# Split high/low down projection for expert 0, with its weight and hidden splits spread over the scalar, Pool and vector engines

A Trainium2 kernel in raw Bass, reviewed for correctness before it was run.

## The reference

~~~python
import numpy as np
import jax
import jax.numpy as jnp
def _softmax(x, axis=-1):
    return jax.nn.softmax(x, axis=axis)
def _gelu(x):
    return jax.nn.gelu(x, approximate=True)
def _silu(x):
    return jax.nn.silu(x)
def _sigmoid(x):
    return jax.nn.sigmoid(x)
def _layernorm(x, axis=-1, eps=1e-05):
    m = jnp.mean(x, axis=axis, keepdims=True)
    v = jnp.var(x, axis=axis, keepdims=True)
    return (x - m) / jnp.sqrt(v + eps)
def _scatter_add(tgt, idx, src, axis=0):
    return tgt.at[idx].add(src)
def _segment_sum(src, seg, n):
    return jax.ops.segment_sum(src, seg, n)
kernel_name = 'mk_vit_tower_d1_tok_img1024_r4_061dac'
def setup_inputs(seed: int=0):
    np.random.seed(seed)
    _w = jnp.asarray
    def _rec_inputs():
        import jax
        import jax.numpy as jnp
        _rk = jax.random.key(seed)
        x = -0.00016672 + 0.999947 * jax.random.normal(jax.random.fold_in(_rk, 1), (32, 3, 96, 96), jnp.float32)
        return x
    x = _rec_inputs()
    def _L0_tok_setup():
        import jax, jax.numpy as jnp
        import numpy as np
        PATCH = 16
        def _patchify(x, p):
            B, C, H, W = x.shape
            nh, nw = (H // p, W // p)
            x = x.reshape(B, C, nh, p, nw, p)
            x = x.transpose(0, 2, 4, 1, 3, 5)
            return x.reshape(B, nh * nw, C * p * p)
        key = jax.random.key(seed)
        k1, k2, k3, k4, k5 = jax.random.split(key, 5)
        B, C, H = (64, 3, 96)
        d_model = 256
        p = PATCH
        num_patches = (H // p) ** 2
        in_dim = p * p * C
        x = jax.random.normal(k1, (B, C, H, H), dtype=jnp.float32)
        bound = 1.0 / np.sqrt(in_dim)
        W = jax.random.uniform(k2, (d_model, in_dim), dtype=jnp.float32, minval=-bound, maxval=bound)
        b = jax.random.uniform(k3, (d_model,), dtype=jnp.float32, minval=-bound, maxval=bound)
        cls_token = jax.random.normal(k4, (1, 1, d_model), dtype=jnp.float32)
        pos_enc = jax.random.normal(k5, (1, num_patches + 1, d_model), dtype=jnp.float32)
        return {'x': x, 'W': W, 'b': b, 'cls_token': cls_token, 'pos_enc': pos_enc}
    _L0_tok_all = _L0_tok_setup()
    _L0_tok_in = {k: v for k, v in _L0_tok_all.items() if k in ('W', 'b', 'cls_token', 'pos_enc')}
    del _L0_tok_all
    def _L0_attn_setup():
        import jax, jax.numpy as jnp
        import numpy as np
        D_MODEL = 256
        RANK = 64
        INIT_ALPHA = 0.5
        key = jax.random.key(seed)
        ks = jax.random.split(key, 12)
        D, R = (D_MODEL, RANK)
        s = 0.02
        return {'x': jax.random.normal(ks[0], (4, 512, D), dtype=jnp.float32), 'Wq': jax.random.normal(ks[1], (D, D), dtype=jnp.float32) * s, 'Wk': jax.random.normal(ks[2], (D, D), dtype=jnp.float32) * s, 'Wo': jax.random.normal(ks[3], (D, D), dtype=jnp.float32) * s, 'U_b': jax.random.normal(ks[4], (D, R), dtype=jnp.float32) * s, 'V_b': jax.random.normal(ks[5], (D, R), dtype=jnp.float32) * s, 'W_b': jax.random.normal(ks[6], (D, R), dtype=jnp.float32) * s, 'bias_b': jnp.zeros((D,), dtype=jnp.float32), 'U_t': jax.random.normal(ks[7], (D, R), dtype=jnp.float32) * s, 'V_t': jax.random.normal(ks[8], (D, R), dtype=jnp.float32) * s, 'W_t': jax.random.normal(ks[9], (D, R), dtype=jnp.float32) * s, 'X_t': jax.random.normal(ks[10], (D, R), dtype=jnp.float32) * s, 'bias_t': jnp.zeros((D,), dtype=jnp.float32), 'alpha': jnp.asarray(INIT_ALPHA, dtype=jnp.float32)}
    _L0_attn_all = _L0_attn_setup()
    _L0_attn_in = {k: v for k, v in _L0_attn_all.items() if k in ('Wq', 'Wk', 'Wo', 'U_b', 'V_b', 'W_b', 'bias_b', 'U_t', 'V_t', 'W_t', 'X_t', 'bias_t', 'alpha')}
    del _L0_attn_all
    def _L0_ffn_setup():
        import jax, jax.numpy as jnp
        import numpy as np
        B, T, D, F_FF, E, TOP_K = (8, 512, 256, 1024, 8, 2)
        CAP_FACTOR = 1.25
        key = jax.random.key(seed)
        ks = jax.random.split(key, 7)
        s = 0.02
        return {'x': jax.random.normal(ks[0], (B, T, D), dtype=jnp.float32), 'w_router': jax.random.normal(ks[1], (D, E), dtype=jnp.float32) * s, 'b_router': jnp.zeros((E,), dtype=jnp.float32), 'w1': jax.random.normal(ks[2], (E, D, F_FF), dtype=jnp.float32) * s, 'b1': jnp.zeros((E, F_FF), dtype=jnp.float32), 'w2': jax.random.normal(ks[3], (E, F_FF, D), dtype=jnp.float32) * s, 'b2': jnp.zeros((E, D), dtype=jnp.float32)}
    _L0_ffn_all = _L0_ffn_setup()
    _L0_ffn_in = {k: v for k, v in _L0_ffn_all.items() if k in ('w_router', 'b_router', 'w1', 'b1', 'w2', 'b2')}
    del _L0_ffn_all
    return {'x': x, 'L0_tok_W': _L0_tok_in['W'], 'L0_tok_b': _L0_tok_in['b'], 'L0_tok_cls_token': _L0_tok_in['cls_token'], 'L0_tok_pos_enc': _L0_tok_in['pos_enc'], 'L0_attn_Wq': _L0_attn_in['Wq'], 'L0_attn_Wk': _L0_attn_in['Wk'], 'L0_attn_Wo': _L0_attn_in['Wo'], 'L0_attn_U_b': _L0_attn_in['U_b'], 'L0_attn_V_b': _L0_attn_in['V_b'], 'L0_attn_W_b': _L0_attn_in['W_b'], 'L0_attn_bias_b': _L0_attn_in['bias_b'], 'L0_attn_U_t': _L0_attn_in['U_t'], 'L0_attn_V_t': _L0_attn_in['V_t'], 'L0_attn_W_t': _L0_attn_in['W_t'], 'L0_attn_X_t': _L0_attn_in['X_t'], 'L0_attn_bias_t': _L0_attn_in['bias_t'], 'L0_attn_alpha': _L0_attn_in['alpha'], 'L0_ffn_w_router': _L0_ffn_in['w_router'], 'L0_ffn_b_router': _L0_ffn_in['b_router'], 'L0_ffn_w1': _L0_ffn_in['w1'], 'L0_ffn_b1': _L0_ffn_in['b1'], 'L0_ffn_w2': _L0_ffn_in['w2'], 'L0_ffn_b2': _L0_ffn_in['b2']}
def reference(x, L0_tok_W, L0_tok_b, L0_tok_cls_token, L0_tok_pos_enc, L0_attn_Wq, L0_attn_Wk, L0_attn_Wo, L0_attn_U_b, L0_attn_V_b, L0_attn_W_b, L0_attn_bias_b, L0_attn_U_t, L0_attn_V_t, L0_attn_W_t, L0_attn_X_t, L0_attn_bias_t, L0_attn_alpha, L0_ffn_w_router, L0_ffn_b_router, L0_ffn_w1, L0_ffn_b1, L0_ffn_w2, L0_ffn_b2):
    import jax
    import jax.numpy as jnp
    def _L0_tok_ref(x, W, b, cls_token, pos_enc):
        import jax, jax.numpy as jnp
        import numpy as np
        PATCH = 16
        def _patchify(x, p):
            B, C, H, W = x.shape
            nh, nw = (H // p, W // p)
            x = x.reshape(B, C, nh, p, nw, p)
            x = x.transpose(0, 2, 4, 1, 3, 5)
            return x.reshape(B, nh * nw, C * p * p)
        B = x.shape[0]
        patches = _patchify(x, PATCH)
        proj = jnp.einsum('bnf,df->bnd', patches, W) + b
        cls = jnp.broadcast_to(cls_token, (B, 1, cls_token.shape[-1]))
        out = jnp.concatenate([cls, proj], axis=1) + pos_enc
        return out
    def _L0_attn_ref(x, Wq, Wk, Wo, U_b, V_b, W_b, bias_b, U_t, V_t, W_t, X_t, bias_t, alpha):
        import jax, jax.numpy as jnp
        import numpy as np
        D_MODEL = 256
        RANK = 64
        INIT_ALPHA = 0.5
        B, T, D = x.shape
        Q = x @ Wq.T
        K = x @ Wk.T
        counts = jnp.arange(1, T + 1, dtype=x.dtype)[None, :, None]
        Z = jnp.cumsum(x, axis=1) / counts
        a_b = Q @ V_b
        c_b = jnp.cumsum(K @ W_b, axis=1)
        bil = a_b * c_b @ U_b.T
        a_t = Q @ V_t
        c_t = jnp.cumsum(K @ W_t, axis=1)
        z_t = Z @ X_t
        tri = a_t * z_t * c_t @ U_t.T
        out = (bil + alpha * tri) / counts + (bias_b + alpha * bias_t)
        return out @ Wo.T
    def _L0_ffn_ref(x, w_router, b_router, w1, b1, w2, b2):
        import jax, jax.numpy as jnp
        import numpy as np
        B, T, D, F_FF, E, TOP_K = (8, 512, 256, 1024, 8, 2)
        CAP_FACTOR = 1.25
        b, t, d = x.shape
        n = b * t
        e = w_router.shape[1]
        xf = x.reshape(n, d)
        logits = xf.astype(jnp.float32) @ w_router + b_router
        gates = jax.nn.softmax(logits, axis=-1)
        topv, topi = jax.lax.top_k(gates, TOP_K)
        cap = max(1, int(CAP_FACTOR * n / e))
        e_flat = topi.reshape(-1)
        g_flat = topv.reshape(-1)
        tok = jnp.repeat(jnp.arange(n), TOP_K)
        onehot = jax.nn.one_hot(e_flat, e, dtype=jnp.int32)
        pos = jnp.cumsum(onehot, axis=0)[jnp.arange(n * TOP_K), e_flat] - 1
        keep = pos < cap
        posc = jnp.minimum(pos, cap - 1)
        buf = jnp.zeros((e, cap, d), x.dtype).at[e_flat, posc].add(jnp.where(keep[:, None], xf[tok], 0.0))
        h = jax.nn.gelu(jnp.einsum('ecd,edf->ecf', buf, w1) + b1[:, None, :], approximate=False)
        out = jnp.einsum('ecf,efd->ecd', h, w2) + b2[:, None, :]
        og = out[e_flat, posc]
        w = jnp.where(keep, g_flat, 0.0).astype(x.dtype)
        y = jnp.zeros((n, d), x.dtype).at[tok].add(w[:, None] * og)
        ws = jnp.zeros((n,), x.dtype).at[tok].add(w)
        y = jnp.where((ws > 0.0)[:, None], y / jnp.maximum(ws, 1e-06)[:, None], y)
        return y.reshape(b, t, d)
    h = _L0_tok_ref(x, L0_tok_W, L0_tok_b, L0_tok_cls_token, L0_tok_pos_enc)
    h = h + _L0_attn_ref(_layernorm(h, axis=-1), L0_attn_Wq, L0_attn_Wk, L0_attn_Wo, L0_attn_U_b, L0_attn_V_b, L0_attn_W_b, L0_attn_bias_b, L0_attn_U_t, L0_attn_V_t, L0_attn_W_t, L0_attn_X_t, L0_attn_bias_t, L0_attn_alpha)
    h = h + _L0_ffn_ref(_layernorm(h, axis=-1), L0_ffn_w_router, L0_ffn_b_router, L0_ffn_w1, L0_ffn_b1, L0_ffn_w2, L0_ffn_b2)
    return h
_drawn_inputs = setup_inputs
def setup_inputs(seed=0):
    import zlib
    import numpy as np
    out = dict(_drawn_inputs(seed))
    spreads = {'L0_attn_bias_b': (0.0, 0.8),
     'L0_attn_bias_t': (0.0, 2.0),
     'L0_ffn_b_router': (0.0, 0.587),
     'L0_ffn_b1': (0.0, 2.0),
     'L0_ffn_b2': (0.0, 0.8)}
    factors = {'L0_attn_Wq': 8.0,
     'L0_attn_Wk': 8.0,
     'L0_attn_U_b': 8.0,
     'L0_attn_V_b': 8.0,
     'L0_attn_W_b': 8.0,
     'L0_attn_U_t': 8.0,
     'L0_attn_V_t': 8.0,
     'L0_attn_W_t': 8.0,
     'L0_attn_X_t': 8.0,
     'L0_ffn_w_router': 3.625,
     'L0_ffn_w1': 5.353,
     'L0_ffn_w2': 3.592}
    for name, (base, spread) in spreads.items():
        noise = np.random.default_rng([zlib.crc32(name.encode()), seed]).standard_normal(out[name].shape)
        drawn = base * np.exp(spread * noise) if base else spread * noise
        out[name] = jnp.asarray(drawn.astype(out[name].dtype))
    for name, factor in factors.items():
        out[name] = (out[name] * factor).astype(out[name].dtype)
    return out
~~~

## The kernel before

This version passed the check below.

Parts that the change does not touch are left out, as marked.

~~~python
import concourse.bass as bass
from concourse import mybir
from contextlib import ExitStack
import numpy as np
B, CH, IMG, PATCH = 32, 3, 96, 16
NP_ = IMG // PATCH
T = NP_ * NP_ + 1
N = B * T
D = 256
KD = D // 128
R = 64
NE, F = 8, 1024
KF = F // 128
CAP = max(1, int(1.25 * N / NE))
SLOT_TILES = 2
PAIRS = KF // 2
SL = CAP + CAP % 2
ST = 96
SIZES = [min(ST, SL - s * ST) for s in range(SLOT_TILES)]
TB = 3
TT = TB * T
NT = -(-N // TT)
LAST = N - (NT - 1) * TT
KP = CH * PATCH * PATCH // 128
GROUPS = [(0, 3), (3, 3), (6, 3), (9, 2)]
KEEP_WARM = 3
WARM_UP = 6
CHOICES = [(0, 6), (6, 5)]
PATCHES = [(t0 * TB, min(B, (t0 + n) * TB)) for t0, n in GROUPS]
NP2 = T - 1
FIRST = PATCHES[0][1] * NP2
PIECES = [(0, 1), (1, 3), (3, KP)]
SPLIT = (1, 2)
PARTED = (0,)
GROUP = GROUPS[0][1] * TT
EVEN = GROUP + GROUP % 2
EPS = 1e-5
VECS = T + 4
FLOOR = -87.5
SC = NE * SLOT_TILES
PARTS = 3
EVEN_ROWS = 16
NOWHERE = 1000.0
# ... lines 44 to 46 left out
C_ID, C_SCALE, C_NEG, C_IOTA, C_IDS, C_TRASH, C_EPS = layout(128, T, TT, SL + 1, 2 * NT, SC, 1)
A_WQ, A_WK, A_WO, A_V, A_W, A_U, A_X = layout(KD * D, KD * D, KD * D, *(4 * [KD * 2 * R]))
# ... lines 49 to 62 left out
def even_runs(rows):
    whole = rows // EVEN_ROWS * EVEN_ROWS
    return [(0, whole), (whole, rows)] if whole < rows else [(0, rows)]
def blocks(a):
    return a.reshape(-1, 128, a.shape[-1]).transpose(1, 0, 2).reshape(128, -1)
def vit_block(nc, first, patches, const, vectors, attn, w1, w2, b2_rows, xrows, out):
    f32r = mybir.dt.float32r
    f32, bf16, i32, u32 = mybir.dt.float32, mybir.dt.bfloat16, mybir.dt.int32, mybir.dt.uint32
    ALU, ACT, AX = mybir.AluOpType, mybir.ActivationFunctionType, mybir.AxisListType
    with ExitStack() as ctx:
        def sb(name, shape, dt=f32):
            return ctx.enter_context(nc.sbuf_tensor(name, shape, dt))
        def sem(name):
            return ctx.enter_context(nc.semaphore(name))
# ... lines 77 to 179 left out
        ps = ctx.enter_context(nc.psum_tensor("ps", [128, 8 * 512], f32))
        def bank(b):
            return ps[:, b * 512:(b + 1) * 512]
        ID_BANK, WEIGHT_BANK = 5, 6
        DOWN_BANKS = (4, 7)
# ... lines 185 to 206 left out
        w1_in = [sem(f"w1_in{q}") for q in range(2)]
        w2_in = [sem(f"w2_in{q}") for q in range(2)]
        onehot_ready, picked = sem("onehot_ready"), sem("picked")
        marks_ready, ids_looked, src_ready, dst_ready = (
            sem(n) for n in ("marks_ready", "ids_looked", "src_ready", "dst_ready"))
        gathered = [sem(f"gathered{q}") for q in range(2)]
        in_turned, buf_ready, half_ready = sem("in_turned"), sem("buf_ready"), sem("half_ready")
        up_done, hid_ready, down_done, out_t_ready = (
            sem(n) for n in ("up_done", "hid_ready", "down_done", "out_t_ready"))
        out_turned, out_s_ready = sem("out_turned"), sem("out_s_ready")
        logits_read, biases_ready = sem("logits_read"), sem("biases_ready")
        slots_known = sem("slots_known")
        w2_high, w2_split = sem("w2_high"), sem("w2_split")
        hid_high, hid_split, low_read = sem("hid_high"), sem("hid_split"), sem("low_read")
        prepared = sem("prepared")
        last_b2_in = sem("last_b2_in")
        A, B_, C, E = range(len(GROUPS))
        UNITS = [("proj", A, 0), ("mac", 0, 1), ("uw", 0, 2), ("proj", B_, 3), ("norm1", A, 0), ("proj", C, 2),
                 ("norm1", B_, 3), ("xn_t", A, 0), ("proj", E, 1), ("zc", A, 3), ("norm1", C, 2), ("norm1", E, 0),
                 ("xn_t", B_, 1), ("a", A, 3), ("zc", B_, 1), ("y", A, 3), ("xn_t", C, 2), ("a", B_, 1),
                 ("norm2", A, 3), ("xn_t", E, 1), ("y", B_, 2), ("zc", C, 1), ("norm2", B_, 2), ("zc", E, 1),
                 ("a", C, 0), ("a", E, 1), ("y", C, 3), ("y", E, 1), ("norm2", C, 1), ("slots", 0, 3),
                 ("norm2", E, 0), ("slots", 1, 2)]
        PLACE = {(kind, n): u for u, (kind, n, _) in enumerate(UNITS)}
        PICK_SLOT = 3
        DVE_ORDER = [("proj", A), ("uw", 0), ("stats1", A), ("rstd1", A), ("proj", B_), ("stats1", B_), ("rstd1", B_),
                     ("proj", C), ("xn_low", A), ("proj", E), ("sums", A), ("stats1", C), ("stats1", E), ("rstd1", C),
                     ("prod", A), ("sums", B_), ("add_up", A), ("rstd1", E), ("prod", B_), ("stats2", A), ("rstd2", A),
                     ("add_up", B_), ("sums", C), ("stats2", B_), ("sums", E), ("prod", C), ("rstd2", B_), ("prod", E),
# ... lines 236 to 238 left out
        ACT_ORDER = [("mac", 0), ("root1", A), ("m_high", 0), ("norm1", A), ("root1", B_), ("xn_high", A), ("norm1", B_),
# ... lines 240 to 242 left out
        LAST_READ = {"proj": "proj", "uw": "uw", "zc": "sums", "a": "prod", "y": "add_up", "slots": "count",
# ... lines 244 to 250 left out
        READS = [last_read(kind, n) for kind, n, _ in UNITS]
        DVE_READS = [step for step in DVE_ORDER if step in READS]
        ACT_READS = [step for step in ACT_ORDER if step in READS]
        def drained(eng, kind, n):
            step = last_read(kind, n)
            if step in DVE_READS:
                eng.wait_ge(dve_drained, DVE_READS.index(step) + 1)
            else:
                eng.wait_ge(act_drained, ACT_READS.index(step) + 1)
        def nth(order, kinds, step):
            return [s for s in order if s[0] in kinds].index(step) + 1
# ... lines 262 to 267 left out
        def filled(eng, kind, n):
            eng.wait_ge(psum_filled, PLACE[kind, n] + 1)
            return slots_at(n) if kind == "slots" else slot(kind, n)
        def rows_of(t):
# ... lines 272 to 287 left out
        def _(sp):
# ... lines 289 to 300 left out
            def load_w2(e, q):
                sp.dma_start(w2_s[q], w2[e].rearrange("(k p) d -> p k d", p=128)).then_inc(w2_in[q], 16)
            for e in range(2):
                if e == 1:
                    sp.wait_ge(psum_filled, PLACE["proj", len(GROUPS) - 1] + 1)
                load_w1(e, e)
                load_w2(e, e)
# ... lines 308 to 326 left out
            with sp.Fori(0, NE // 2 - 1) as i:
                for q in range(2):
                    e = 2 * i + q + 2
                    sp.wait_ge(up_done, (e - 1) * PAIRS)
                    load_w1(e, q)
                    sp.wait_ge(down_done, (e - 1) * KD)
                    load_w2(e, q)
            sp.wait_ge(added, NE * 16 * SLOT_TILES)
        @block.gpsimd
        def _(pool):
            pool.memset(mean_mat[:, :], 1.0 / D).then_inc(pool_set, 1)
            pool.memset(zeros[:, :], 0.0).then_inc(pool_set, 1)
            pool.memset(u_scale[:, :], 1.0).then_inc(pool_set, 1)
            pool.memset(ones[:, :], 1.0).then_inc(pool_set, 1)
            pool.memset(logit[:, NT - 1:NT], 0.0).then_inc(pool_set, 1)
            def by_image(ap):
                return ap.rearrange("p (b t) -> p b t", t=T)
            images = by_image(same_image[:, :])
            pool.memset(images[:, :, 0:1], 0.0).then_inc(pool_set, 1)
            pool.memset(images[:, :, 1:T], 1.0).then_inc(pool_set, 1)
            def per_image(rows, n):
                return scale[rows].rearrange("p (b t) -> p b t", b=1).broadcast_to((128 - R, n, T))
            pool.wait_ge(const_in, 16)
            pool.tensor_copy(by_image(z_s[0:R, :]), per_image(slice(0, R), B)).then_inc(pool_step, 1)
            for m, factor in enumerate((m_a, m_c, xt_pad)):
                pool.wait_ge(m_high, m + 1)
                pool.tensor_tensor(m_l[:, m], factor[:, :, :], m_h[:, m], ALU.subtract).then_inc(m_split, 1)
            pool_steps = 1
            for n in (A, B_, C):
                c0, c1 = group_cols(n)
                pool.wait_ge(z_summed, nth(DVE_ORDER, ("sums",), ("sums", n)))
                pool.tensor_tensor(by_image(z_s[R:, c0:c1]), by_image(z_s[R:, c0:c1]),
                                   per_image(slice(R, 128), (c1 - c0) // T), ALU.mult).then_inc(pool_step, 1)
                pool_steps += 1
                pool.wait_ge(pool_step, pool_steps)
                drained(pool, "zc", n)
                pool.tensor_tensor(prod[:, c0:c1], prod[:, c0:c1], z_s[:, c0:c1], ALU.mult).then_inc(scaled, 1)
            def gather(e, q):
                if e > SLOT_TILES:
                    pool.wait_ge(in_turned, e - 2)
                for s in range(SLOT_TILES):
                    c = e * SLOT_TILES + s
                    pool.indirect_dma_start(
                        out=rows_in[q][0:SIZES[s], s, :], out_offset=None, in_=xrows[:, :],
                        in_offset=bass.IndirectOffsetOnAxis(ap=src_row[0:SIZES[s], c:c + 1], axis=0),
                    ).then_inc(gathered[q], 16)
            def add_out(e, q):
                if e == 0:
                    pool.wait_ge(out_stored, 16 * (len(SIZES) + len(GROUPS) * len(even_runs(TT)) + len(even_runs(LAST))))
                else:
                    pool.wait_ge(added, e * 16 * SLOT_TILES)
                pool.sem_inc(out_free, 1)
                for s in range(SLOT_TILES):
                    if s == 0 or e == NE - 1:
                        pool.wait_ge(out_s_ready, e + s + 1)
                    c = e * SLOT_TILES + s
                    pool.indirect_dma_start(
# ... lines 384 to 386 left out
            for g, (t0, n) in enumerate(GROUPS):
                pool.wait_ge(rows_stored[g], 16 * (len(even_runs(TT)) + (t0 + n == NT) * len(even_runs(LAST))))
            pool.wait_ge(src_ready, 1)
            gather(1, 1)
            gather(2, 0)
            pool.wait_ge(dst_ready, 1)
            for e in range(1, NE):
                add_out(e - 1, (e - 1) % 2)
# ... lines 395 to 398 left out
        def _(act):
            def copy(dst, src):
                return act.activation(dst, src, ACT.Copy)
            def take_roots(kind, g):
# ... lines 403 to 430 left out
            for i, (a, b) in enumerate(PIECES):
                act.wait_ge(first_in[i], 16)
                copy(tok_h[:, a:b], tok_wt[:, a:b]).then_inc(tok_high, 1)
            def patches_high(g):
                act.wait_ge(patch_in[g], 16)
                for k in range(KP):
                    if g != SPLIT[0] and k < KP - 1:
                        act.wait_ge(patch_used, (SPLIT.index(g) - 1) * (KP - 1) + k + 1)
                    elif g != SPLIT[0]:
                        act.wait_ge(psum_filled, PLACE["proj", g - 1] + 1)
                    copy(patch_h[:, k], raw_patches(g)[:, k]).then_inc(patch_high, 1)
            patches_high(SPLIT[0])
            for kind, n in ACT_ORDER:
                if kind == "mac":
                    p = filled(act, kind, n)
                    copy(m_a[:, :, :], p[:, 0:256].rearrange("p (k r) -> p k r", k=KD))
                    copy(m_c[:, :, :], p[:, 256:512].rearrange("p (k r) -> p k r", k=KD)).then_inc(act_drained, 1)
                    patches_high(SPLIT[1])
                    act.wait_ge(const_in, 16)
                elif kind in ("root1", "root2"):
                    take_roots(kind, n)
                elif kind == "m_high":
                    drained(act, "mac", 0)
                    for m, factor in enumerate((m_a, m_c, xt_pad)):
                        copy(m_h[:, m], factor[:, :, :]).then_inc(m_high, 1)
                elif kind == "norm1":
                    act.wait_ge(stats1_ready, nth(DVE_ORDER, ("rstd1",), ("rstd1", n)))
                    normalise(slot("norm1", n), n, 0).then_inc(act_drained, 1)
                elif kind == "xn_high":
                    p = filled(act, "xn_t", n).rearrange("p (k s) -> p k s", k=KD)
                    w = group_width(n)
                    copy(xn_h[:, :, 0:w], p[:, :, 0:w]).then_inc(xn_high, 1)
                elif kind == "xn_copy":
                    p = filled(act, "xn_t", n).rearrange("p (k s) -> p k s", k=KD)
                    w = group_width(n)
                    copy(xn_t[n % 2][:, :, 0:w], p[:, :, 0:w]).then_inc(act_drained, 1)
                elif kind == "norm2":
                    rows2(n)
                    keep2(n)
                elif kind == "rows2":
                    rows2(n)
                elif kind == "keep2":
                    keep2(n)
            act.wait_ge(below_ready, 1)
            act.activation(expd[:, :, :], below[:, :, :], ACT.Exp).then_inc(exp_ready, 1)
            act.activation(idle[:, :], eps_col[0:1], ACT.Gelu)
            def hidden(e, q, pair):
                if pair == 0:
                    act.wait_ge(biases_ready, e + 1)
                act.wait_ge(up_done, e * PAIRS + pair + 1)
                for f in (2 * pair, 2 * pair + 1):
                    ins = act.activation(hid[:, f, :], bank(pair)[:, (f % 2) * SL:(f % 2 + 1) * SL], ACT.Gelu,
                                         bias=b1_cur[q][:, f:f + 1])
                ins.then_inc(hid_ready, 1)
            def split_w2_high(e, q):
                act.wait_ge(w2_in[q], 8 * (e - q) + 16)
                for pair in range(PAIRS):
                    f = slice(2 * pair, 2 * pair + 2)
                    copy(w2_h[q][:, f], w2_s[q][:, f]).then_inc(w2_high, 1)
            def read_low(e):
                for k in range(KD):
                    act.wait_ge(down_done, e * KD + k + 1)
                    copy(out_low[:, k], bank(DOWN_BANKS[k])[:, SL:2 * SL]).then_inc(low_read, 1)
            def weigh(e, q):
                act.wait_ge(out_turned, e + 1)
                act.wait_ge(coef_ready, e + 1)
                act.wait_ge(out_free, e + 1)
                for s, size in enumerate(SIZES):
                    ins = act.activation(out_s[q][0:size, s, :], bank(6)[0:size, s * D:(s + 1) * D], ACT.Copy,
                                         scale=coef_cur[q][0:size, s:s + 1])
                ins.then_inc(out_s_ready, 1)
            act.wait_ge(picked, 1)
            copy(buf_t[0][:, 1:], pick_slot[:, 1:]).then_inc(half_ready, 1)
            for pair in range(PAIRS):
                hidden(0, 0, pair)
            split_w2_high(1, 1)
            with act.Fori(0, NE // 2 - 1) as i:
                for j in range(2):
                    e = 2 * i + 1 + j
                    hidden(e, 1 - j, 0)
                    weigh(e - 1, j)
                    for pair in range(1, PAIRS):
                        hidden(e, 1 - j, pair)
                    split_w2_high(e + 1, j)
                    read_low(e)
            hidden(NE - 1, 1, 0)
            weigh(NE - 2, 0)
            for pair in range(1, PAIRS):
                hidden(NE - 1, 1, pair)
        @block.vector
        def _(dve):
# ... lines 522 to 564 left out
            for i, (a, b) in enumerate(PIECES):
                dve.wait_ge(tok_high, i + 1)
                dve.tensor_tensor(tok_l[:, a:b], tok_wt[:, a:b], tok_h[:, a:b], ALU.subtract).then_inc(tok_split, 1)
            def patches_low(g):
                for k in range(KP):
                    dve.wait_ge(patch_high, SPLIT.index(g) * KP + k + 1)
                    dve.tensor_tensor(patch_l[:, k], raw_patches(g)[:, k], patch_h[:, k], ALU.subtract
                                      ).then_inc(patch_split, 1)
# ... lines 573 to 575 left out
            def choose(g):
# ... lines 577 to 579 left out
                top1 = largest[:, ts].rearrange("p (t a) -> p t a", a=1).broadcast_to((TT, n, NE))
                dve.wait_ge(stats2_ready, nth(DVE_ORDER, ("rstd2",), ("rstd2", (B_, E)[g])))
                step(dve.tensor_tensor(logit[:, ts], logit[:, ts],
                                       b_router_s.rearrange("p (a e) -> p a e", a=1).broadcast_to((TT, n, NE)), ALU.add))
# ... lines 584 to 591 left out
                step(dve.tensor_tensor(is_one[:, ts], grid(iota_slot[:, 0:NE], n, 2, NE), spread(which[:, ts, 0:2], n, NE),
                                       ALU.is_equal))
                dve.tensor_tensor(chosen[:, ts], is_one[:, ts, 0], is_one[:, ts, 1], ALU.add).then_inc(chosen_ready, 1)
            def add_up(n):
                c0, c1 = group_cols(n)
# ... lines 597 to 617 left out
            def know(g):
                ts = slice(CHOICES[g][0], sum(CHOICES[g]))
                drained(dve, "slots", g)
                dve.tensor_reduce(slot_of[:, ts], by_expert[:, ts], AX.X, ALU.add).then_inc(slots_known, 1)
                dve.wait_ge(slots_known, g + 1)
            def running_sums(n):
# ... lines 624 to 630 left out
            def multiply(n):
# ... lines 632 to 639 left out
                else:
                    dve.wait_ge(scaled, (A, B_, C).index(n) + 1)
                p = filled(dve, "a", n)
                dve.tensor_tensor(prod[:, c0:c1], p[:, 0:c1 - c0], prod[:, c0:c1], ALU.mult).then_inc(dve_drained, 1)
            for kind, n in DVE_ORDER:
# ... lines 645 to 666 left out
                elif kind == "xn_low":
                    w = group_width(n)
                    p = filled(dve, "xn_t", n).rearrange("p (k s) -> p k s", k=KD)[:, :, 0:w]
                    dve.wait_ge(xn_high, PARTED.index(n) + 1)
                    dve.tensor_tensor(xn_l[:, :, 0:w], p, xn_h[:, :, 0:w], ALU.subtract).then_inc(dve_drained, 1)
                elif kind == "sums":
                    running_sums(n)
# ... lines 674 to 679 left out
                elif kind == "place":
                    place(n)
                elif kind == "count":
                    count(n)
                elif kind == "know":
                    know(n)
            def per_token(c, n):
                return c.rearrange("p (t a) -> p t a", a=1).broadcast_to((TT, NT, n))
            def weigh_tokens():
                dve.wait_ge(exp_ready, 1)
                dve.tensor_reduce(every[:, :], expd[:, :, 0:NE], AX.X, ALU.add)
                step(dve.tensor_tensor(weight[:, :, :], expd[:, :, NE:], kept[:, :, :], ALU.mult))
                step(dve.tensor_reduce(got[:, :], weight[:, :, :], AX.X, ALU.add))
                step(dve.scalar_tensor_tensor(got[:, :], every[:, :], 1e-6, got[:, :], ALU.mult, ALU.max))
                step(dve.reciprocal(got[:, :], got[:, :]))
                step(dve.tensor_tensor(weight[:, :, :], weight[:, :, :], per_token(got[:, :], 2), ALU.mult))
                for c in range(PARTS):
                    step(dve.tensor_copy(parts[:, :, :, c], weight[:, :, :]))
                    if c < PARTS - 1:
                        step(dve.tensor_tensor(weight[:, :, :], weight[:, :, :], parts[:, :, :, c], ALU.subtract))
                for k in range(2):
                    for c in range(PARTS):
                        ins = dve.tensor_tensor(w_marks[:, :, k, c], at_q[:, :, k],
                                                parts[:, :, k, c:c + 1].broadcast_to((TT, NT, SC)), ALU.mult)
                ins.then_inc(weights_ready, 1)
            def read_ids():
                dve.wait_ge(ids_looked, 1)
                row, tile = bank(ID_BANK)[0:ST, 0:SC], bank(ID_BANK)[0:ST, SC:2 * SC]
                step(dve.tensor_copy(slot_id[:, :], row))
                step(dve.scalar_tensor_tensor(slot_id[:, :], tile, float(TT), slot_id[:, :], ALU.mult, ALU.add))
                dve.tensor_scalar(src_row[:, :], slot_id[:, :], -1.0, 0.0, ALU.add, ALU.max).then_inc(src_ready, 1)
                dve.tensor_scalar(src_f[:, :], slot_id[:, :], -1.0, 0.0, ALU.add, ALU.max)
                step(dve.scalar_tensor_tensor(dst_f[:, :], slot_id[:, :], 0.0, trash, ALU.is_equal, ALU.mult))
                step(dve.tensor_tensor(dst_row[:, :], src_f[:, :], dst_f[:, :], ALU.add))
            def read_weights():
# ... lines 715 to 717 left out
                step(dve.tensor_tensor(coef[:, :], coef[:, :], part[1], ALU.add))
                dve.tensor_tensor(coef[:, :], coef[:, :], part[2], ALU.add).then_inc(dst_ready, 1)
                dve.wait_ge(dst_ready, 1)
            def take_in(e, q, first=False):
                if first:
                    dve.wait_ge(picked, 1)
                    src = pick_slot
                else:
                    dve.wait_ge(in_turned, e)
                    src = wide(bank(5)[:, 0:KD * SL])
                half = slice(0, 1 if first else KD)
                dve.tensor_copy(buf_t[q][:, half], src[:, half]).then_inc(buf_ready, 1)
                dve.tensor_copy(b1_cur[q][:, :], b1_t[:, bass.ds(e * KF, KF)])
                dve.tensor_copy(b2_cur[q][:, :], b2_t[:, bass.ds(e * KD, KD)]).then_inc(biases_ready, 1)
            def split_hidden(e):
                for pair in range(PAIRS):
                    f = slice(2 * pair, 2 * pair + 2)
                    dve.wait_ge(hid_ready, e * PAIRS + pair + 1)
                    dve.tensor_copy(hid_hl[:, f, 0], hid[:, f]).then_inc(hid_high, 1)
                    dve.wait_ge(hid_high, (e - 1) * PAIRS + pair + 1)
                    dve.tensor_tensor(hid_hl[:, f, 1], hid[:, f], hid_hl[:, f, 0], ALU.subtract).then_inc(hid_split, 1)
            def split_w2_low(e, q, pairs):
                for pair in pairs:
                    f = slice(2 * pair, 2 * pair + 2)
                    dve.wait_ge(w2_high, (e - 1) * PAIRS + pair + 1)
                    dve.tensor_tensor(w2_l[q][:, f], w2_s[q][:, f], w2_h[q][:, f], ALU.subtract).then_inc(w2_split, 1)
            def read_both(e, q):
                for k in range(KD):
                    dve.wait_ge(low_read, (e - 1) * KD + k + 1)
                    ins = dve.scalar_tensor_tensor(out_t[:, k, :], bank(DOWN_BANKS[k])[:, 0:SL], b2_cur[q][:, k:k + 1],
                                                   out_low[:, k], ALU.add, ALU.add)
                ins.then_inc(out_t_ready, 1)
            def read_out(e, q):
                for k in range(KD):
                    dve.wait_ge(down_done, e * KD + k + 1)
                    ins = dve.tensor_scalar(out_t[:, k, :], bank(DOWN_BANKS[k])[:, 0:SL], b2_cur[q][:, k:k + 1],
                                            None, ALU.add)
                ins.then_inc(out_t_ready, 1)
            dve.tensor_tensor(below[:, :, 0:NE], logit[:, :, :], per_token(largest[:, :], NE), ALU.subtract)
            dve.tensor_tensor(below[:, :, NE:], top2[:, :, 0:2], per_token(largest[:, :], 2), ALU.subtract
                              ).then_inc(below_ready, 1)
            dve.tensor_scalar(upper[:, :, :], slot_of[:, :, :], float(ST), None, ALU.is_ge)
            dve.tensor_scalar(kept[:, :, :], slot_of[:, :, :], float(CAP), None, ALU.is_lt)
            step(dve.tensor_scalar(lost[:, :, :], slot_of[:, :, :], float(CAP), NOWHERE, ALU.is_ge, ALU.mult))
            dve.scalar_tensor_tensor(slot_q[:, :, :], which[:, :, 0:2], float(SLOT_TILES), upper[:, :, :], ALU.mult, ALU.add)
            step(dve.scalar_tensor_tensor(slot_p[:, :, :], upper[:, :, :], -float(ST), slot_of[:, :, :], ALU.mult, ALU.add))
            step(dve.tensor_tensor(slot_p[:, :, :], slot_p[:, :, :], lost[:, :, :], ALU.add))
            dve.tensor_tensor(at_q[:, :, :, :], grid(iota_slot[:, 0:SC], NT, 2, SC), spread(slot_q[:, :, :], NT, SC), ALU.is_equal)
            def find_slots(a, b):
                return dve.tensor_tensor(at_p[:, a:b], grid(iota_slot[:, 0:ST], b - a, 2, ST),
                                         spread(slot_p[:, a:b], b - a, ST), ALU.is_equal)
            find_slots(0, 3)
            take_in(0, 0, first=True)
            step(find_slots(3, NT))
            for k in range(2):
                for c in range(2):
                    ins = dve.tensor_tensor(id_marks[:, :, k, c], at_q[:, :, k],
                                            ids.rearrange("p (t c) -> p t c", c=2)[:, :, c:c + 1].broadcast_to((TT, NT, SC)),
                                            ALU.mult)
            ins.then_inc(marks_ready, 1)
            read_ids()
            weigh_tokens()
            read_weights()
            take_in(1, 1)
            for e in range(2):
                dve.tensor_copy(coef_cur[e][:, :], coef[:, e * SLOT_TILES:(e + 1) * SLOT_TILES]).then_inc(coef_ready, 1)
            read_out(0, 0)
            split_w2_low(1, 1, range(PAIRS))
            with dve.Fori(0, NE // 2 - 1) as i:
                for j in range(2):
                    e = 2 * i + 1 + j
                    split_hidden(e)
                    split_w2_low(e + 1, j, range(0, 2))
                    take_in(e + 1, j)
                    split_w2_low(e + 1, j, range(2, PAIRS))
                    dve.wait_ge(out_s_ready, e)
                    dve.tensor_copy(coef_cur[j][:, :], coef[:, bass.ds((e + 1) * SLOT_TILES, SLOT_TILES)]
                                    ).then_inc(coef_ready, 1)
                    read_both(e, 1 - j)
            def last_coef(s, size):
                c = (NE - 1) * SLOT_TILES + s
# ... lines 799 to 805 left out
            for s, size in enumerate(SIZES):
                dve.wait_ge(down_done, (NE - 1) * KD + s + 1)
                dve.scalar_tensor_tensor(out_s[1][0:size, s, :], bank(DOWN_BANKS[s])[0:size, 0:D], last_coef(s, size),
                                         last_bias[0:size, s], ALU.mult, ALU.add).then_inc(out_s_ready, 1)
        @block.tensor
        def _(pe):
# ... lines 812 to 854 left out
            for u, (kind, n, _slot) in enumerate(UNITS):
# ... lines 856 to 877 left out
                elif kind == "proj":
                    nb = PATCHES[n][1] - PATCHES[n][0]
                    if n in SPLIT:
                        pe.wait_ge(tok_split, len(PIECES))
                        products = [(tok_h, patch_h), (tok_l, patch_h), (tok_h, patch_l)]
                        for k in range(KP):
                            pe.wait_ge(patch_split, SPLIT.index(n) * KP + k + 1)
                            for m, (w, x) in enumerate(products):
                                for d in range(KD):
# ... lines 887 to 944 left out
                elif kind == "slots":
# ... lines 946 to 954 left out
                    for lag in range(c):
                        ins = pe.matmul(p[:, lag * NE:c * NE], ones[:, :], own[:, 0:(c - lag) * NE],
                                        start=False, stop=lag == c - 1)
                ins.then_inc(psum_filled, 1)
                if (kind, n) == ("norm2", E):
                    pick(0)
                if (kind, n) == ("slots", 1):
                    keep_warm(KEEP_WARM)
            def turn_in(e, q):
# ... lines 964 to 968 left out
                ins.then_inc(in_turned, 1)
            def up(e, q, pair, reused):
                if pair == 0:
                    pe.wait_ge(w1_in[q], 8 * (e - q) + 16)
                    pe.wait_ge(buf_ready, e + 1)
                if reused:
                    pe.wait_ge(hid_ready, (e - 1) * PAIRS + pair + 1)
                for f in (2 * pair, 2 * pair + 1):
                    for k in range(KD):
                        ins = pe.matmul(bank(pair)[:, (f % 2) * SL:(f % 2 + 1) * SL], w1_s[q][:, k, f * 128:(f + 1) * 128],
                                        buf_t[q][:, k, :], start=k == 0, stop=k == KD - 1)
                ins.then_inc(up_done, 1)
            def down(e, q, d, blocks, reused):
                for f in blocks:
                    if reused and f == 0:
                        pe.wait_ge(out_t_ready, e)
                    if d == 0 and f % 2 == 0:
                        pe.wait_ge(hid_ready, e * PAIRS + f // 2 + 1)
                    ins = pe.matmul(bank(DOWN_BANKS[d])[:, 0:SL], w2_s[q][:, f, d * 128:(d + 1) * 128], hid[:, f, :],
                                    start=f == 0, stop=f == KF - 1)
                ins.then_inc(down_done, 1)
            def down_split(e, q, d, blocks):
                dst = bank(DOWN_BANKS[d])
                if blocks[0] == 0:
                    pe.wait_ge(out_t_ready, e)
                for f in blocks:
                    if d == 0 and f % 2 == 0:
                        pe.wait_ge(hid_split, (e - 1) * PAIRS + f // 2 + 1)
                    cols = slice(d * 128, (d + 1) * 128)
                    pe.matmul(dst[:, 0:2 * SL], w2_h[q][:, f, cols], hid_hl[:, f].rearrange("p a s -> p (a s)"),
                              start=f == 0, stop=False)
                    ins = pe.matmul(dst[:, 0:SL], w2_l[q][:, f, cols], hid_hl[:, f, 0], start=False, stop=f == KF - 1)
                if blocks[-1] == KF - 1:
                    ins.then_inc(down_done, 1)
            def turn_out(e):
                pe.wait_ge(out_t_ready, e + 1)
                for s, size in enumerate(SIZES):
                    for k in range(KD):
                        ins = pe.transpose(bank(6)[0:size, s * D + k * 128:s * D + (k + 1) * 128],
                                           out_t[:, k, s * ST:s * ST + size], ident)
                ins.then_inc(out_turned, 1)
            def down_rows(e, q, s):
                dst = bank(DOWN_BANKS[s])[0:SIZES[s], 0:D]
                if s == 0:
                    pe.wait_ge(out_t_ready, e)
                for f in range(KF):
                    high, low = (hid_hl[:, f, i, s * ST:s * ST + SIZES[s]] for i in range(2))
                    if s == 0 and f % 2 == 0:
                        pe.wait_ge(hid_high, (e - 1) * PAIRS + f // 2 + 1)
                    pe.matmul(dst, high, w2_h[q][:, f, :], start=f == 0, stop=False)
                    pe.matmul(dst, high, w2_l[q][:, f, :], start=False, stop=False)
                    if s == 0 and f % 2 == 0:
                        pe.wait_ge(hid_split, (e - 1) * PAIRS + f // 2 + 1)
                    ins = pe.matmul(dst, low, w2_h[q][:, f, :], start=False, stop=f == KF - 1)
                ins.then_inc(down_done, 1)
            def expert(e, q, first=False, last=False):
                up(e, q, 0, not first)
                if not first:
                    turn_out(e - 1)
                for pair in range(1, PAIRS):
                    up(e, q, pair, not first)
                    if first and pair == 1:
                        pe.wait_ge(marks_ready, 1)
                        look_up(id_marks, bank(ID_BANK)[0:ST, 0:2 * SC]).then_inc(ids_looked, 1)
                if first:
                    pe.wait_ge(w2_in[q], 8 * (e - q) + 16)
                    down(e, q, 0, range(KF), False)
                    turn_in(e + 1, 1 - q)
                    pe.wait_ge(weights_ready, 1)
                    look_up(w_marks, bank(WEIGHT_BANK)[0:ST, 0:PARTS * SC]).then_inc(weights_looked, 1)
                    down(e, q, 1, range(KF), False)
                    return
                pe.wait_ge(w2_split, e * PAIRS)
                if last:
                    for s in range(SLOT_TILES):
                        down_rows(e, q, s)
                    return
                down_split(e, q, 0, range(KF - 2))
                turn_in(e + 1, 1 - q)
                down_split(e, q, 0, range(KF - 2, KF))
                down_split(e, q, 1, range(KF))
            pick(len(CHOICES) - 1).then_inc(picked, 1)
            drained(pe, "norm2", len(GROUPS) - 1)
# ... lines 1052 to 1058 left out
def kernel(x, L0_tok_W, L0_tok_b, L0_tok_cls_token, L0_tok_pos_enc, L0_attn_Wq, L0_attn_Wk, L0_attn_Wo,
# ... lines 1060 to 1086 left out
    args = [nc.dram_tensor(name, a.shape, f32, kind="ExternalInput").ap() for name, a in arrays.items()]
    args.append(nc.dram_tensor("xrows", (N, D), f32).ap())
    args.append(nc.dram_tensor("out_rows", (N + SL, D), f32, kind="ExternalOutput").ap())
# ... lines 1090 to 1093 left out
~~~

## The change

Expert 0 was the only expert whose down projection still ran as a plain product of `w2_s` and `hid`. The change gives it the same three-product high/low form as the other experts. Its `w2` halves are prepared early, the high part on the scalar engine and the low part on Pool, in gaps of the attention phase. Its hidden halves are prepared by the scalar and vector engines during routing, and the `hid_high`, `hid_split` and `low_read` counts now start at expert 0.

~~~diff
--- before.py
+++ after.py
@@ -216,8 +216,9 @@
         out_turned, out_s_ready = sem("out_turned"), sem("out_s_ready")
         logits_read, biases_ready = sem("logits_read"), sem("biases_ready")
         slots_known = sem("slots_known")
         w2_high, w2_split = sem("w2_high"), sem("w2_split")
+        first_high, first_low = sem("first_high"), sem("first_low")
         hid_high, hid_split, low_read = sem("hid_high"), sem("hid_split"), sem("low_read")
         prepared = sem("prepared")
         last_b2_in = sem("last_b2_in")
         A, B_, C, E = range(len(GROUPS))
@@ -351,17 +352,26 @@
             for m, factor in enumerate((m_a, m_c, xt_pad)):
                 pool.wait_ge(m_high, m + 1)
                 pool.tensor_tensor(m_l[:, m], factor[:, :, :], m_h[:, m], ALU.subtract).then_inc(m_split, 1)
             pool_steps = 1
+            def first_w2_low(blocks):
+                for f in blocks:
+                    pool.wait_ge(first_high, f // 2 + 1)
+                    pool.tensor_tensor(w2_l[0][:, f], w2_s[0][:, f], w2_h[0][:, f], ALU.subtract).then_inc(first_low, 1)
+                    pool.wait_ge(first_low, f + 1)
             for n in (A, B_, C):
                 c0, c1 = group_cols(n)
+                if n == C:
+                    first_w2_low(range(0, 4))
                 pool.wait_ge(z_summed, nth(DVE_ORDER, ("sums",), ("sums", n)))
                 pool.tensor_tensor(by_image(z_s[R:, c0:c1]), by_image(z_s[R:, c0:c1]),
                                    per_image(slice(R, 128), (c1 - c0) // T), ALU.mult).then_inc(pool_step, 1)
                 pool_steps += 1
                 pool.wait_ge(pool_step, pool_steps)
                 drained(pool, "zc", n)
                 pool.tensor_tensor(prod[:, c0:c1], prod[:, c0:c1], z_s[:, c0:c1], ALU.mult).then_inc(scaled, 1)
+                pool.wait_ge(scaled, (A, B_, C).index(n) + 1)
+            first_w2_low(range(4, KF))
             def gather(e, q):
                 if e > SLOT_TILES:
                     pool.wait_ge(in_turned, e - 2)
                 for s in range(SLOT_TILES):
@@ -439,8 +449,14 @@
                     elif g != SPLIT[0]:
                         act.wait_ge(psum_filled, PLACE["proj", g - 1] + 1)
                     copy(patch_h[:, k], raw_patches(g)[:, k]).then_inc(patch_high, 1)
             patches_high(SPLIT[0])
+            def first_w2_high(pairs):
+                act.wait_ge(w2_in[0], 16)
+                act.wait_ge(psum_filled, PLACE["proj", SPLIT[-1]] + 1)
+                for pair in pairs:
+                    f = slice(2 * pair, 2 * pair + 2)
+                    copy(w2_h[0][:, f], w2_s[0][:, f]).then_inc(first_high, 1)
             for kind, n in ACT_ORDER:
                 if kind == "mac":
                     p = filled(act, kind, n)
                     copy(m_a[:, :, :], p[:, 0:256].rearrange("p (k r) -> p k r", k=KD))
@@ -455,8 +471,10 @@
                         copy(m_h[:, m], factor[:, :, :]).then_inc(m_high, 1)
                 elif kind == "norm1":
                     act.wait_ge(stats1_ready, nth(DVE_ORDER, ("rstd1",), ("rstd1", n)))
                     normalise(slot("norm1", n), n, 0).then_inc(act_drained, 1)
+                    if n == E:
+                        first_w2_high(range(0, 2))
                 elif kind == "xn_high":
                     p = filled(act, "xn_t", n).rearrange("p (k s) -> p k s", k=KD)
                     w = group_width(n)
                     copy(xn_h[:, :, 0:w], p[:, :, 0:w]).then_inc(xn_high, 1)
@@ -466,8 +484,10 @@
                     copy(xn_t[n % 2][:, :, 0:w], p[:, :, 0:w]).then_inc(act_drained, 1)
                 elif kind == "norm2":
                     rows2(n)
                     keep2(n)
+                    if n == A:
+                        first_w2_high(range(2, PAIRS))
                 elif kind == "rows2":
                     rows2(n)
                 elif kind == "keep2":
                     keep2(n)
@@ -502,9 +522,13 @@
             act.wait_ge(picked, 1)
             copy(buf_t[0][:, 1:], pick_slot[:, 1:]).then_inc(half_ready, 1)
             for pair in range(PAIRS):
                 hidden(0, 0, pair)
+                act.wait_ge(hid_ready, pair + 1)
+                f = slice(2 * pair, 2 * pair + 2)
+                copy(hid_hl[:, f, 0], hid[:, f]).then_inc(hid_high, 1)
             split_w2_high(1, 1)
+            read_low(0)
             with act.Fori(0, NE // 2 - 1) as i:
                 for j in range(2):
                     e = 2 * i + 1 + j
                     hidden(e, 1 - j, 0)
@@ -685,19 +709,22 @@
                     know(n)
             def per_token(c, n):
                 return c.rearrange("p (t a) -> p t a", a=1).broadcast_to((TT, NT, n))
             def weigh_tokens():
+                first_hidden_low(1)
                 dve.wait_ge(exp_ready, 1)
                 dve.tensor_reduce(every[:, :], expd[:, :, 0:NE], AX.X, ALU.add)
                 step(dve.tensor_tensor(weight[:, :, :], expd[:, :, NE:], kept[:, :, :], ALU.mult))
                 step(dve.tensor_reduce(got[:, :], weight[:, :, :], AX.X, ALU.add))
                 step(dve.scalar_tensor_tensor(got[:, :], every[:, :], 1e-6, got[:, :], ALU.mult, ALU.max))
                 step(dve.reciprocal(got[:, :], got[:, :]))
                 step(dve.tensor_tensor(weight[:, :, :], weight[:, :, :], per_token(got[:, :], 2), ALU.mult))
+                first_hidden_low(2)
                 for c in range(PARTS):
                     step(dve.tensor_copy(parts[:, :, :, c], weight[:, :, :]))
                     if c < PARTS - 1:
                         step(dve.tensor_tensor(weight[:, :, :], weight[:, :, :], parts[:, :, :, c], ALU.subtract))
+                first_hidden_low(3)
                 for k in range(2):
                     for c in range(PARTS):
                         ins = dve.tensor_tensor(w_marks[:, :, k, c], at_q[:, :, k],
                                                 parts[:, :, k, c:c + 1].broadcast_to((TT, NT, SC)), ALU.mult)
@@ -733,26 +760,24 @@
                 for pair in range(PAIRS):
                     f = slice(2 * pair, 2 * pair + 2)
                     dve.wait_ge(hid_ready, e * PAIRS + pair + 1)
                     dve.tensor_copy(hid_hl[:, f, 0], hid[:, f]).then_inc(hid_high, 1)
-                    dve.wait_ge(hid_high, (e - 1) * PAIRS + pair + 1)
+                    dve.wait_ge(hid_high, e * PAIRS + pair + 1)
                     dve.tensor_tensor(hid_hl[:, f, 1], hid[:, f], hid_hl[:, f, 0], ALU.subtract).then_inc(hid_split, 1)
+            def first_hidden_low(pair):
+                f = slice(2 * pair, 2 * pair + 2)
+                dve.wait_ge(hid_high, pair + 1)
+                dve.tensor_tensor(hid_hl[:, f, 1], hid[:, f], hid_hl[:, f, 0], ALU.subtract).then_inc(hid_split, 1)
             def split_w2_low(e, q, pairs):
                 for pair in pairs:
                     f = slice(2 * pair, 2 * pair + 2)
                     dve.wait_ge(w2_high, (e - 1) * PAIRS + pair + 1)
                     dve.tensor_tensor(w2_l[q][:, f], w2_s[q][:, f], w2_h[q][:, f], ALU.subtract).then_inc(w2_split, 1)
             def read_both(e, q):
                 for k in range(KD):
-                    dve.wait_ge(low_read, (e - 1) * KD + k + 1)
+                    dve.wait_ge(low_read, e * KD + k + 1)
                     ins = dve.scalar_tensor_tensor(out_t[:, k, :], bank(DOWN_BANKS[k])[:, 0:SL], b2_cur[q][:, k:k + 1],
                                                    out_low[:, k], ALU.add, ALU.add)
-                ins.then_inc(out_t_ready, 1)
-            def read_out(e, q):
-                for k in range(KD):
-                    dve.wait_ge(down_done, e * KD + k + 1)
-                    ins = dve.tensor_scalar(out_t[:, k, :], bank(DOWN_BANKS[k])[:, 0:SL], b2_cur[q][:, k:k + 1],
-                                            None, ALU.add)
                 ins.then_inc(out_t_ready, 1)
             dve.tensor_tensor(below[:, :, 0:NE], logit[:, :, :], per_token(largest[:, :], NE), ALU.subtract)
             dve.tensor_tensor(below[:, :, NE:], top2[:, :, 0:2], per_token(largest[:, :], 2), ALU.subtract
                               ).then_inc(below_ready, 1)
@@ -774,15 +799,16 @@
                     ins = dve.tensor_tensor(id_marks[:, :, k, c], at_q[:, :, k],
                                             ids.rearrange("p (t c) -> p t c", c=2)[:, :, c:c + 1].broadcast_to((TT, NT, SC)),
                                             ALU.mult)
             ins.then_inc(marks_ready, 1)
+            first_hidden_low(0)
             read_ids()
             weigh_tokens()
+            take_in(1, 1)
             read_weights()
-            take_in(1, 1)
             for e in range(2):
                 dve.tensor_copy(coef_cur[e][:, :], coef[:, e * SLOT_TILES:(e + 1) * SLOT_TILES]).then_inc(coef_ready, 1)
-            read_out(0, 0)
+            read_both(0, 0)
             split_w2_low(1, 1, range(PAIRS))
             with dve.Fori(0, NE // 2 - 1) as i:
                 for j in range(2):
                     e = 2 * i + 1 + j
@@ -977,24 +1003,15 @@
                     for k in range(KD):
                         ins = pe.matmul(bank(pair)[:, (f % 2) * SL:(f % 2 + 1) * SL], w1_s[q][:, k, f * 128:(f + 1) * 128],
                                         buf_t[q][:, k, :], start=k == 0, stop=k == KD - 1)
                 ins.then_inc(up_done, 1)
-            def down(e, q, d, blocks, reused):
-                for f in blocks:
-                    if reused and f == 0:
-                        pe.wait_ge(out_t_ready, e)
-                    if d == 0 and f % 2 == 0:
-                        pe.wait_ge(hid_ready, e * PAIRS + f // 2 + 1)
-                    ins = pe.matmul(bank(DOWN_BANKS[d])[:, 0:SL], w2_s[q][:, f, d * 128:(d + 1) * 128], hid[:, f, :],
-                                    start=f == 0, stop=f == KF - 1)
-                ins.then_inc(down_done, 1)
-            def down_split(e, q, d, blocks):
+            def down_split(e, q, d, blocks, reused=True):
                 dst = bank(DOWN_BANKS[d])
-                if blocks[0] == 0:
+                if reused and blocks[0] == 0:
                     pe.wait_ge(out_t_ready, e)
                 for f in blocks:
                     if d == 0 and f % 2 == 0:
-                        pe.wait_ge(hid_split, (e - 1) * PAIRS + f // 2 + 1)
+                        pe.wait_ge(hid_split, e * PAIRS + f // 2 + 1)
                     cols = slice(d * 128, (d + 1) * 128)
                     pe.matmul(dst[:, 0:2 * SL], w2_h[q][:, f, cols], hid_hl[:, f].rearrange("p a s -> p (a s)"),
                               start=f == 0, stop=False)
                     ins = pe.matmul(dst[:, 0:SL], w2_l[q][:, f, cols], hid_hl[:, f, 0], start=False, stop=f == KF - 1)
@@ -1013,13 +1030,13 @@
                     pe.wait_ge(out_t_ready, e)
                 for f in range(KF):
                     high, low = (hid_hl[:, f, i, s * ST:s * ST + SIZES[s]] for i in range(2))
                     if s == 0 and f % 2 == 0:
-                        pe.wait_ge(hid_high, (e - 1) * PAIRS + f // 2 + 1)
+                        pe.wait_ge(hid_high, e * PAIRS + f // 2 + 1)
                     pe.matmul(dst, high, w2_h[q][:, f, :], start=f == 0, stop=False)
                     pe.matmul(dst, high, w2_l[q][:, f, :], start=False, stop=False)
                     if s == 0 and f % 2 == 0:
-                        pe.wait_ge(hid_split, (e - 1) * PAIRS + f // 2 + 1)
+                        pe.wait_ge(hid_split, e * PAIRS + f // 2 + 1)
                     ins = pe.matmul(dst, low, w2_h[q][:, f, :], start=False, stop=f == KF - 1)
                 ins.then_inc(down_done, 1)
             def expert(e, q, first=False, last=False):
                 up(e, q, 0, not first)
@@ -1030,14 +1047,15 @@
                     if first and pair == 1:
                         pe.wait_ge(marks_ready, 1)
                         look_up(id_marks, bank(ID_BANK)[0:ST, 0:2 * SC]).then_inc(ids_looked, 1)
                 if first:
-                    pe.wait_ge(w2_in[q], 8 * (e - q) + 16)
-                    down(e, q, 0, range(KF), False)
+                    pe.wait_ge(first_low, KF)
+                    down_split(e, q, 0, range(KF), False)
+                    down_split(e, q, 1, range(KF - 2), False)
                     turn_in(e + 1, 1 - q)
+                    down_split(e, q, 1, range(KF - 2, KF))
                     pe.wait_ge(weights_ready, 1)
                     look_up(w_marks, bank(WEIGHT_BANK)[0:ST, 0:PARTS * SC]).then_inc(weights_looked, 1)
-                    down(e, q, 1, range(KF), False)
                     return
                 pe.wait_ge(w2_split, e * PAIRS)
                 if last:
                     for s in range(SLOT_TILES):
~~~

## The check

The check is the build for the chip, then a run in the instruction-level simulator with its race detector on. The run must end, and the outputs must be finite and agree with the reference within bounds. The ways it can end:

A. it passes
B. a data race: two accesses to the same memory (SBUF, PSUM or DRAM) that nothing orders, a PSUM bank conflict among them
C. a semaphore race: a wait that different increments can meet, or an increment or clear that is not ordered with a wait and can change what the wait sees
D. deadlock or hang: instructions wait on each other for ever, whether the build finds the cycle, the simulator stops, or the run times out
E. NaN or inf turns up in an output or on the way
F. wrong values: finite, but they differ from the reference by more than the check allows
G. a read of memory that was never written or still holds another tile's data, or an access out of bounds
H. the build refuses the kernel: no space, an operand or instruction that the hardware rules do not allow, or a check of the builder such as low-precision accumulation
I. the chip stops the program with an error

## The review, before the run

**Early writes to `w2_h[0]` and `w2_l[0]` (least trusted).** Both were first written inside the expert loop; now they are written during attention. If they overlay earlier buffers, order matters, and the allocations are not shown. `first_w2_high` waits on `psum_filled, PLACE["proj", SPLIT[-1]] + 1`, so the PE has finished both split projections and with them `tok_h`, `tok_l`, `patch_h` and `patch_l`. Pool's write of `w2_l[0]` follows through `first_high`. An overlay of something read later could race. `hid_hl`, `out_low` and `buf_t[1]` are also written earlier than before. Nothing visible shows such an overlay.

**`first_high` and `first_low`.** ACT adds 2 after `norm1` E and 2 after `norm2` A, 4 in all. Pool waits for `f // 2 + 1`, at most 4, and adds 8. PE waits `first_low, KF`, which is 8. This needs `("norm2", A)` in `ACT_ORDER` rather than a `rows2`/`keep2` pair; those lines are hidden.

**Deadlock in the attention phase.** Before group C, Pool waits for ACT's `norm1` E. That needs DVE's `rstd1` E, which precedes `prod` C, the first step needing Pool's C product. `prod` A and `prod` B need only `scaled` 1 and 2, which Pool has already given. Pool's second wait comes after `scaled` 3, and `norm2` A needs `rstd2` A, also before `prod` C. There is no cycle.

**Deadlock around expert 0.**
- DVE issues `first_hidden_low(0)` after `marks_ready`, and pairs 1 to 3 inside `weigh_tokens`. Each needs only ACT's copy of that pair, hence `up_done` of that pair.
- PE's id look-up follows pair 1 and needs `marks_ready`, already given.
- `take_in(1, 1)` now precedes `read_weights`. It needs `in_turned` 1, hence `hid_split` 4, `first_low` 8 and `gather(1, 1)`. All are available by then, since `src_ready` comes from `read_ids`.
- PE's weight look-up needs `weights_ready`, given before `take_in(1, 1)`.
- ACT's `read_low(0)` needs `down_done` 2, and PE reaches that without any later ACT work.

**`hid_high`.** ACT gives 4 for expert 0, then DVE gives 4 for each of experts 1 to 7, 32 in all. DVE waits for 4 in `first_hidden_low(3)` before its own first increment, so the two producers are ordered. `split_hidden(1)` waits for 5 to 8. `down_rows` at e = 7 waits for 29 to 32.

**`hid_split`, `low_read`, `down_done`.** `hid_split` is 4 per expert, matching `e * PAIRS + f // 2 + 1`. `low_read` gains `KD` per expert from expert 0, matching `e * KD + k + 1`. For expert 0, bank 4 ends with one `down_done`. Bank 7 is computed as `range(KF - 2)` and then the rest, and only the second part increments, so the total is 2.

**Reuse of buffers.**
- `hid` is overwritten by `hidden(1, ...)` after `up_done` 5. PE issues that after waiting for `hid_split` 4, so DVE's reads are over.
- `hid_hl` is rewritten after `hid_ready` 5, behind PE's down products for expert 0.
- `w2_s[0]` is reloaded after `down_done` 2, behind ACT's and Pool's reads through `first_low`.
- `w2_h[0]` and `w2_l[0]` are rewritten for expert 2 only after `w2_in[0]` reaches 32, so after the same `down_done`.
- `out_low` is rewritten after `down_done` 3, which needs `out_t_ready` 1, hence `read_both(0, 0)`.

**PSUM.** Output is 2·186 = 372 columns, within one bank. `start=f == 0` is on the wide product, so the low columns are initialised; the narrow product accumulates. `turn_in` between the parts touches bank 5 only, so by the Trainium skill's PSUM page its flags cannot disturb bank 7. ACT and DVE never read one down bank together, because `read_both` waits for `low_read`. Bank 6 is read in `read_weights` before `out_t_ready` allows `turn_out(0)`.

**Dtypes and numerics.** Pool's subtraction has a precedent in `m_l`, and ACT's copy into a high half in `w2_h`. The three products match experts 1 to 6. All `SL` columns of both halves are written. No new tensor is allocated.

Chances: A 81%, B 7%, C 2%, D 4%, E 1%, F 2%, G 1%, H 2%, I 0%.
Forecast: A.

## The result

The version passed the check. It also gave the right result on a Trainium2 chip.

## Why

**Expert 0 joins the counts from zero.** ACT gives `hid_high` 4 times for expert 0, and DVE gives it 4 times for each later expert. DVE has waited for 4 in `first_hidden_low(3)` before its own first increment, so no wait can be met by the wrong engine's increment. The bases moved together: `e * PAIRS + pair + 1`, `e * PAIRS + f // 2 + 1` and `e * KD + k + 1`. Had `split_hidden` kept `(e - 1)`, its waits for expert 1 would have been 1 to 4, already met by ACT's increments. DVE's subtraction would then have read `hid_hl[:, f, 0]` with nothing ordering it after its own copy (not run).

**The order of DVE and PE around expert 0.** On PE, `turn_in(e + 1, 1 - q)` follows the whole of bank 4's product, which waits for `hid_split` up to 4. Those four increments come from `first_hidden_low(0)` and from the three calls inside `weigh_tokens()`. On DVE, `take_in(1, 1)` stands after `weigh_tokens()`, so DVE waits for `in_turned` only after giving everything PE needs to reach `turn_in`. With `take_in(1, 1)` ahead of `weigh_tokens()`, DVE would wait for PE while PE waited for `hid_split` 2 (not run). `weights_ready` also comes before that wait, so PE's look-up after `turn_in` is served.

**The early weight halves.** ACT waits for `w2_in[0]` at 16 and for `psum_filled` at 6, since `("proj", C)` is unit 5. It gives `first_high` 2 + 2 = 4 times. Pool waits for `f // 2 + 1`, at most 4, and gives `first_low` 8 times; PE waits for `KF` = 8. PE no longer reads `w2_s[0]`, so losing its own `w2_in` wait is harmless. The reload of `w2_s[0]` for expert 2 waits for `down_done` 2, which lies behind `first_low` 8 and so behind ACT's and Pool's reads.

**Pool in the attention phase.** Before group C's product, Pool waits for halves that ACT makes after `norm1` E. DVE has `("rstd1", E)` before `("prod", B_)` and `("prod", C)`, and only the latter needs Pool's third `scaled`. Had the norm depended on `prod` C, Pool and DVE would have waited on each other (not run).

**Reuse of `hid` and `hid_hl`.** `hidden(1, ...)` needs `up_done` 5, which PE gives after passing `hid_split` 4, so DVE has read `hid`. `split_hidden(1)` needs `hid_ready` 5, behind PE's products for expert 0, so `hid_hl` has been read. ACT's copy of its own `hid` is covered by `act.wait_ge(hid_ready, pair + 1)`.

**PSUM.** The wide product covers 2 · 186 = 372 columns and alone carries `start=f == 0`; the narrow one has `start=False`. A start on both would have cleared the bits of the wide result and lost part of the sum, by the zero-region rule on the Trainium skill's PSUM page (not run). `turn_in` between the two pieces of bank 7's chain writes bank 5, so it leaves bank 7's bits alone. Bank 5's earlier ids were read before `src_ready`, on which the gather depends. `read_both` waits for `low_read`, so ACT and DVE do not read one down bank together.

**Not settled.** The allocations are left out, so whether `w2_h[0]` or `w2_l[0]` overlays an attention buffer cannot be read off; the race detector's silence covers the orders that this run needed. Parts of both step orders and the body of `turn_in` are also left out. No run of this version leaves out Pool's added waits on `scaled` and `first_low` (the version before had neither, but it also lacked the new Pool work), so it is open whether they are needed.

## On a chip

A simulator pass leaves open how real engine timing interleaves, and whether a collision or a stale same-engine read shows only on silicon; the Trainium skill's PSUM and VectorE pages describe both hazards. The chip result given for this version was right, but nothing shown says how many runs it covers.

## The review in hindsight

The forecast was right. The deciding step was the walk around expert 0, which placed `take_in(1, 1)` after all four `first_hidden_low` calls and after `weights_ready`, together with the recount of `hid_high` as 4 from ACT and then 4 per expert from DVE. That answered both the deadlock question around expert 0 and the two-producer question, mostly from visible lines; the body of `turn_in` and the last expert's hidden split are left out.

Two points were thinner. For Pool's wait before group C, the review said "There is no cycle" after following only the DVE side of `norm1` E; what ACT does before that step is partly left out, so the claim was firmer than its support. The review also did not mention the added waits on `scaled` and `first_low` after Pool's own instructions. Naming the possible overlay of `w2_h[0]` and `w2_l[0]` as the least trusted place was sound, since the allocations are not visible.

## What to carry to other kernels

When a special first trip is folded into the general form, recount every semaphore whose base shifts, and check that no wait on a semaphore with two producers can be met by the wrong engine's increment, as here, where a wait stands between the last increment of one and the first of the other. When work moves earlier on one engine, list what that engine has already given before each new wait, and follow the other engines' order up to the awaited increment. In PSUM, when a wide and a narrow product accumulate into the same columns of one bank, check that only the first one issued in each accumulation carries the start flag.
